# A change to a kernel

A Trainium2 kernel in raw Bass for eight cores. Each change is traced through the code before it is run; then its result is given, and at the end why.

## The inputs

From the reference program:

~~~python
kernel_name = 'mk_cond_resid_d2_seqx_r8_f7ff6c'
~~~

The reference program's inputs, by name, type and shape, before any split over the cores:

~~~text
x: float32 [128, 32, 512]
itok_B_78_3631: int32 [128]
itok_B_2_6: int32 [128]
L0_cond_log_dt: float32 [32]
L0_cond_C: float32 [32, 64, 2]
L0_cond_log_A_real: float32 [32, 64]
L0_cond_A_imag: float32 [32, 64]
L0_cond_D: float32 [32]
L1_cond_W_gate: float32 [1376, 512]
L1_cond_W_up: float32 [1376, 512]
L1_cond_W_down: float32 [512, 1376]
L1_cond_A_gate: float32 [1, 16, 16, 512]
L1_cond_B_gate: float32 [1, 16, 1376, 16]
L1_cond_A_up: float32 [1, 16, 16, 512]
L1_cond_B_up: float32 [1, 16, 1376, 16]
L1_cond_A_down: float32 [1, 16, 16, 1376]
L1_cond_B_down: float32 [1, 16, 512, 16]
~~~

## The kernel

This version passes the check below. Parts that the changes do not touch are left out, as marked.

~~~python
from contextlib import ExitStack
import concourse.bass as bass
from concourse import mybir
F32 = mybir.dt.float32
F16 = mybir.dt.float16
I32 = mybir.dt.int32
ALU = mybir.AluOpType
ACT = mybir.ActivationFunctionType
P = 128
CORES = 8
NB_ALL, NH, NL = 128, 32, 512
NB = NB_ALL // CORES
TOK = NB * NH
NST = 64
FF = 1376
R = 16
NAD = 16
KL = NL // P
FT = (FF + P - 1) // P
G4 = 4
NGRP = NB // G4
GT = G4 * NH
NPAIR = NB // 2
PT = 2 * NH
CA, CC = 16, 32
NE = CA + CC
CHUNK = 64
KZ = 2 * CHUNK + NL
STRIP = KZ - CHUNK
HG = 8
NHG = NH // HG
HQ = HG // 2
XCOL = KL * NB
S_K, S_X, S_W, S_T, S_ACT, S_T2 = 256.0, 8.0, 256.0, 4.0, 4.0, 2.0
G_SCALE = S_X * S_W
Y_SCALE = S_K * S_X
O_SCALE = S_ACT * S_W
assert S_T * S_W == 0.5 * G_SCALE and S_T2 * S_W == 0.5 * O_SCALE
TWO_PI = 6.283185307179586
PI_HI = 6.28125
PI_LO = TWO_PI - PI_HI
INV_HI = 0.15915493667125702
INV_LO = 1 / TWO_PI - INV_HI
TURN = 6.283185
# ... lines 45 to 47 left out
MAGIC = 12582912.0
EXP_C = [0.00139411, 0.00836917, 0.04166635, 0.16666505, 0.5, 1.0]
WP = 2 * KL * P
WD0 = 2 * KL * FF
NW = WD0 + FT * NL
PIECES = [(m * WP, min(WP, WD0 - m * WP)) for m in range(FT)]
PIECES += [(c, min(WP, NW - c)) for c in range(WD0, NW, WP)]
NRAW, NGU = 3, 4
EARLY = 5
SPLIT_AT = [[5], [6], [7], [8], [9], [10, 11], [12], [13], [14, 15], [16], []]
ORDER = list(range(EARLY)) + [i for s in SPLIT_AT for i in s]
assert sorted(ORDER) == list(range(len(PIECES))) and len(SPLIT_AT) == FT
C_PAR, C_D = 0, 5 * NH
C_LAG = C_D + NH
C_LPOS = C_LAG + NE
C_TMASK = C_LPOS + XCOL
C_HPI = C_TMASK + GT
C_BIAS2 = C_HPI + 1
C_SIGN = C_BIAS2 + 1
C_QUARTER = C_SIGN + 1
C_ONE = C_QUARTER + 1
C_ID = C_ONE + CA
N_SMALL = C_ID + P
NIDX = 2 + NGRP
N_INT = NB + 2 * NIDX
PASSES = ((0, 0), (1, 0), (0, 1))
NEARLY = 3
BANKS = ((0, 1), (2, 3), (6, 7), (5, 4))
WARM = 28
AHEAD = 8
DOWN_BANK = (4, 0, 1, 2, 3)
AD_BEFORE = (7, 8, 9)
AD_PARTS = ((0, 1), (2, 3), (4, 5), (6, 7), (8, 9), (10,))
def build(nc, small, ints, xr, xa, wall, a_tab, b_tab, ad_tab, bd_tab, out):
    ctx = ExitStack()
    with ctx:
        def sb(name, shape, dt):
            return ctx.enter_context(nc.sbuf_tensor(name, shape, dt))
        def sem(name):
            return ctx.enter_context(nc.semaphore(name))
        kd = nc.dram_tensor("kd", [NHG * 2, KZ * HG], F16, kind="Internal").ap()
# ... lines 89 to 100 left out
        stage = sb("stage", [P, 2 * 2 * 2 * FF], F16)
# ... lines 102 to 112 left out
        XR = NH * 4 * NB * 2
        xr_hl = early[:, 0:2 * XR].rearrange("p (e h n) -> p e h n", e=2, h=NH)
        xr_h, xr_l = xr_hl[:, 0], xr_hl[:, 1]
# ... lines 116 to 119 left out
        o1 = 2 * FT * TOK
        sg = early[:, o1:o1 + 4 * TOK].bitcast(F32).rearrange("p (s n) -> p s n", s=2)
        kd_zeros = tf[0:2 * NHG].rearrange("p q n -> p (q n)").bitcast(F16)[:, 0:(P - 1) * HG]
        xr_raw = stage[0:CHUNK, 0:2 * XR].bitcast(F32)
        b_dense = stage[:, :].rearrange("p (s e f) -> p s e f", s=2, e=2)
        ad_rows = stage[:, 0:4 * FF].bitcast(F32).rearrange("p (i n) -> p i n", i=2)
        bd_raw = stage[:, 4 * FF:4 * FF + 2 * NGRP * NL].bitcast(F32).rearrange("p (q n) -> p q n", q=NGRP)
# ... lines 127 to 133 left out
        kt = bp[:].rearrange("p j g f -> p (j g f)").bitcast(F32)
        kt0 = [0]
        A_RAW = 2 * 2 * NL
        def table(n):
            kt0[0] += HG * n
            assert kt0[0] <= NPAIR * FF - A_RAW
            return kt[:, kt0[0] - HG * n:kt0[0]].rearrange("p (h n) -> p h n", h=HG)
        theta, turns, sin_t, mag = [[table(NE) for _ in range(NHG)] for _ in range(4)]
        cos_t, g1, g2 = [[table(CA) for _ in range(NHG)] for _ in range(3)]
        fac2 = [table(CC) for _ in range(NHG)]
        a_rows = kt[:, NPAIR * FF - A_RAW:].rearrange("p (i n) -> p i n", i=2)
        FAC1, FAC2 = slice(0, CA), slice(CA, NE)
        c0 = [0]
        def col(n=NH):
            c0[0] += n
            assert c0[0] <= 62 * NH
            return chain[:, c0[0] - n:c0[0]]
# ... lines 151 to 154 left out
        lags = small_sb[:, C_LAG:C_LPOS]
# ... lines 156 to 164 left out
        eg_k, eg_r, eg_p, u3, eg_o, t_im = [col() for _ in range(6)]
        d_re, d_im, den, u1, u2, a_re2 = [col() for _ in range(6)]
# ... lines 167 to 172 left out
        def term(x4, o, i):
            return x4[:, (2 * o + i) * NH:(2 * o + i + 1) * NH]
        ps = ctx.enter_context(nc.psum_tensor("ps", [P, 8, 512], F32))
        K_BANK = (0, 1, 2, 3)
        Y_BANK = (6, 4, 6, 4)
        A_BANK = (4, 0)
        DOWN_AFTER = [max(m for m in range(FT) if DOWN_BANK[k] in BANKS[m % len(BANKS)]) for k in range(2)]
        T_BANK, T2_BANK = 4, 5
        HALVES = (slice(0, NHG // 2), slice(NHG // 2, NHG))
        T2_AFTER = max(m for m in range(FT) if T2_BANK in BANKS[m % len(BANKS)])
        s_par, s_small, s_gbd = [sem(n) for n in ("parameters_in", "small_in", "bd_in")]
        s_ga, s_gad = [[sem(f"{n}_in{i}") for i in range(2)] for n in ("a", "ad")]
        s_xa = [sem(f"x_in{g}") for g in range(NHG)]
        s_xr = [sem(f"xr_in{i}") for i in range(NHG)]
        s_w = [sem(f"w_in{i}") for i in range(NRAW)]
        s_gb = [sem(f"b_in{i}") for i in range(2)]
        s_idx, s_zero, s_issued = sem("idx_ready"), sem("zeros_ready"), sem("gather_issued")
        s_v, s_a = sem("vector_step"), sem("trig_ready")
        s_mag, s_exp = sem("decay_exponents_ready"), sem("decays_ready")
        s_theta, s_fac2 = sem("angles_ready"), sem("second_factors_ready")
        s_k, s_kh, s_kl = [sem(n) for n in ("kernels_summed", "kernel_high", "kernel_low")]
        s_kz = sem("kernel_zeros_stored")
        s_kw = [sem(f"kernel_stored{i}") for i in range(NHG)]
        s_strip = [sem(f"strips_in{i}") for i in range(NHG)]
        s_xrh, s_xrs, s_xrc = [sem(n) for n in ("xr_high", "xr_scaled", "xr_copied")]
        s_xrl, s_xrd = sem("xr_low"), sem("last_xr_low")
        s_y, s_ym, s_x1, s_xh, s_xl = [sem(n) for n in ("conv_done", "conv_masked", "x1_ready", "x1_high", "x1_low")]
        s_yl, s_ys = sem("conv_low_copied"), sem("conv_parts_summed")
        s_wh, s_wl = sem("w_high"), sem("w_low")
# ... lines 202 to 213 left out
        N_SMALL_DMA = 2
        B_PACKS = (3 * 4, 2 * 4)
        def fsize(m):
            return min(P, FF - m * P)
        def raw_view(i):
            n = PIECES[ORDER[i]][1]
            return wraw[:, i % NRAW, 0:n]
        def split_views(i):
            p = ORDER[i]
            c, n = PIECES[p]
            if p < FT:
                return wgu[:, p % NGU, 0, 0:n], wgu[:, p % NGU, 1, 0:n]
            return wd[:, 0, c - WD0:c - WD0 + n], wd[:, 1, c - WD0:c - WD0 + n]
        def split_count(piece):
            return ORDER.index(piece) + 1
        def conv_sums(g, e):
            banks = ps[:, Y_BANK[g]:Y_BANK[g] + 2, :].rearrange("p j (n e b) -> p (j n) e b", e=2, b=NB)
            return banks[:, :, e]
        def turned_a(i, half):
            return ps[:, A_BANK[i] + half, :].rearrange("p (k n) -> p k n", k=2)
        def a_part(e, i, half):
            return a_hl[:, e, 2 * half:2 * half + 2, 2 * i:2 * i + 2].rearrange("p k q g b r -> p k (q g b r)")
        def late_pair(blk, jq):
            return (blk * 4 + jq + 1) * 2 * FF > 2 * (NPAIR * FF - A_RAW)
        def group_x1(g):
            return x1[:, g].rearrange("p j k h b -> p (j k h b)")
        def group_xs(g, e):
            return xs[:, e, g].rearrange("p j k h b -> p (j k h b)")
        def tokens(x):
            return x.rearrange("p (h b) -> p h b", b=NB)
        def adapters(x, q):
            return tokens(x)[:, :, q * G4:(q + 1) * G4]
        def by_quads(x):
            return x.rearrange("p (g n) -> p g n", n=HQ * NB)
        def pair_t(t, ph):
            return t.rearrange("p (q f) (h b) -> p q f h b", f=2, b=2)[:, :, ph]
        def pair_cols(t, ph):
            return t.rearrange("p q (h b) -> p q h b", b=G4)[:, :, :, 2 * ph:2 * ph + 2]
        def ad_round(i):
            return range(4 * i, min(4 * i + 4, FT))
        def ad_bank(m):
            return BANKS[(AD_BEFORE[m // 4] + 2) % len(BANKS)][m % 4 // 2]
        def turned_ad(ms):
            n = len(ms) * P * 2
            return ps[0:fsize(ms[0]), ad_bank(ms[0]), 0:n].rearrange("p (q n) -> p q n", n=G4 * R)
        def ad_part(e, ms):
            return ad_hl[0:fsize(ms[0]), ms[0]:ms[-1] + 1, :, e].rearrange("p m q b r -> p (m q) (b r)")
        def kernel_store(eng, i):
            dst = bass.AP(kd.tensor, (i * 2 * KZ + P - 1) * HG, [[CC * HG, CA], [KZ * HG, 2], [1, CC * HG]])
            eng.dma_start(dst, khl[:, i].rearrange("a e c h -> a e (c h)")).then_inc(s_kw[i], 16)
        def strip_load(eng, g, e):
            src = bass.AP(kd.tensor, (g * 2 + e) * KZ * HG, [[HG, CHUNK], [1, STRIP * HG]])
            eng.dma_start(strips[g][e * CHUNK:(e + 1) * CHUNK].rearrange("p n h -> p (n h)"),
                          src).then_inc(s_strip[g], 16)
        block = ctx.enter_context(nc.Block())
        V = {}
        @block.vector
        def _(dve):
            v = nc.vector
            at = V
            def op(name, ins):
                at[name] = len(at) + 1
                ins.then_inc(s_v, 1)
            def after(name):
                dve.wait_ge(s_v, at[name])
            def bc(x, m):
                return x.unsqueeze(2).to_broadcast([x.shape[0], x.shape[1], m])
# ... lines 281 to 294 left out
            def fill():
                if between:
                    name, emit = between.pop(0)
                    if name == "c00":
                        dve.wait_ge(s_small, 16 * N_SMALL_DMA)
                    if name in needs:
                        after(needs[name])
                    op(name, emit())
# ... lines 303 to 343 left out
            def decay_step():
                name, before, emit = decay.pop(0)
                after(before)
                op(name, emit())
# ... lines 348 to 362 left out
            after("m5")
            op("t_im", stt(t_im, u2, INV_LO, t_im, ALU.mult, ALU.add))
            decay_step()
            def turn(i):
                dve.wait_ge(s_theta, i + 1)
                op(f"round_a{i}", ts(turns[i][:, :, FAC1], theta[i][:, :, FAC1], MAGIC, None, ALU.add))
                op(f"round_b{i}", ts(turns[i][:, :, FAC2], theta[i][:, :, FAC2], quarter, MAGIC, ALU.add, ALU.add))
            def fraction(i):
                after(f"round_b{i}")
                op(f"turn{i}", stt(theta[i], turns[i], MAGIC, theta[i], ALU.subtract, ALU.subtract))
            def size(i):
                after(f"turn{i}")
                op(f"size{i}", stt(turns[i][:, :, FAC1], theta[i][:, :, FAC1], -1.0, theta[i][:, :, FAC1],
                                   ALU.mult, ALU.max))
            after("t_im")
            op("s1", ts(u1, t_im, MAGIC, None, ALU.add))
            decay_step()
            after("s1")
            op("th1", stt(th1, u1, MAGIC, t_im, ALU.subtract, ALU.subtract))
            decay_step()
            after("th1")
# ... lines 384 to 393 left out
            decay_step()
            size(0)
            decay_step()
            after("a2")
            op("minus_a_re", ts(term(a4, 1, 1), are, -1.0, None, ALU.mult))
            op("den", v.reciprocal(den, u3))
            after("den")
            op("a4", tt(a4.rearrange("p (o n) -> p o n", o=4), a4.rearrange("p (o n) -> p o n", o=4),
                        den.unsqueeze(1).to_broadcast([P, 4, NH]), ALU.mult))
            assert not decay and not between
            dve.wait_ge(s_a, 2)
            after("g_exp")
            after("a4")
# ... lines 407 to 410 left out
            def two_sums(name, o, x4, x2):
                op(name + "_m", tt(m4.rearrange("p (o n) -> p o n", o=2), x4.rearrange("p (o n) -> p o n", o=2),
                                   x2.unsqueeze(1).to_broadcast([P, 2, 2 * NH]), ALU.mult))
                m = m4.rearrange("p (o i n) -> p o i n", o=2, i=2)
                after(name + "_m")
                op(name, tt(o.rearrange("p (o n) -> p o n", o=2), m[:, :, 0], m[:, :, 1], ALU.add))
# ... lines 417 to 420 left out
            def factors(i):
                hs = slice(i * HG, (i + 1) * HG)
                dve.wait_ge(s_a, 2 + 3 * (i + 1))
                after("pq")
                op(f"g1{i}", tt(g1[i], bc(coef_p[:, hs], CA), cos_t[i], ALU.mult))
                op(f"g2{i}", tt(g2[i], bc(coef_q[:, hs], CA), sin_t[i][:, :, FAC1], ALU.mult))
                dve.wait_ge(s_exp, i + 1)
                after(f"g2{i}")
                op(f"g12{i}", tt(g1[i], g1[i], g2[i], ALU.add))
                after(f"g12{i}")
                op(f"factors{i}", tt(g1[i], g1[i], mag[i][:, :, FAC1], ALU.mult))
            def kernel_low(i):
                dve.wait_ge(s_kh, i + 1)
                hi, lo = [khl[:, i, e].rearrange("a c h -> a (c h)") for e in range(2)]
                v.scalar_tensor_tensor(lo, ps[0:CA, K_BANK[i], 0:HG * CC], S_K, hi, ALU.mult,
                                       ALU.subtract).then_inc(s_kl, 1)
            def phases(i):
                turn(i)
                fraction(i)
                size(i)
            def xr_copy(q):
                if q < NHG - 1:
                    dve.wait_ge(s_xrl, q + 1)
                else:
                    dve.wait_ge(s_xrd, 1)
                heads = slice(q * HG, (q + 1) * HG)
                v.tensor_copy(xr_hl[CHUNK:P, :, heads].rearrange("p e h n -> p e (h n)"),
                              xr_hl[0:CHUNK, :, heads].rearrange("p e h n -> p e (h n)")).then_inc(s_xrc, 1)
            def xr_low(q):
                dve.wait_ge(s_xrh, q + 1)
                heads = slice(q * HG, (q + 1) * HG)
                v.scalar_tensor_tensor(xr_l[0:CHUNK, heads].rearrange("p h n -> p (h n)"),
                                       xr_raw[:, q * XR // NHG:(q + 1) * XR // NHG], S_X,
                                       xr_h[0:CHUNK, heads].rearrange("p h n -> p (h n)"),
                                       ALU.mult, ALU.subtract).then_inc(s_xrd, 1)
            factors(0)
            phases(1)
            kernel_low(0)
            phases(2)
            xr_copy(0)
            factors(1)
            phases(3)
            kernel_low(1)
            factors(2)
            factors(3)
            kernel_low(2)
            xr_copy(1)
            def w_low(i):
                hi, lo = split_views(i)
                dve.wait_ge(s_wh, i + 1)
                v.scalar_tensor_tensor(lo, raw_view(i), S_W, hi, ALU.mult, ALU.subtract).then_inc(s_wl, 1)
            def b_low(i, half):
                cols = slice(half * FF, (half + 1) * FF)
                dve.wait_ge(s_bh, i + 1)
                v.scalar_tensor_tensor(b_dense[:, i, 1, cols], b_raw[i][:, cols], S_W, b_dense[:, i, 0, cols],
                                       ALU.mult, ALU.subtract).then_inc(s_bl, 1)
            def pair_b_low(jq):
                dve.wait_ge(s_bl, 4)
                if late_pair(1, jq):
                    dve.wait_ge(s_at, 2)
                v.tensor_copy(bp[64:96, 4 + jq].rearrange("p g f -> p (g f)"),
                              b_dense[32 * jq:32 * jq + 32, 1, 1, :]).then_inc(s_pkl, 1)
            def a_low(i):
                for half in range(2):
                    dve.wait_ge(s_ah, 2 * i + half + 1)
                    v.scalar_tensor_tensor(a_part(1, i, half), turned_a(i, half), S_W, a_part(0, i, half), ALU.mult,
                                           ALU.subtract).then_inc(s_al, 1)
            def conv_add(g):
                ym = tf[:].rearrange("p q n -> p (q n)")
                ym_j = ym.rearrange("p (j k h b) -> p j k h b", j=2, k=KL, h=HQ)
                mask_h = mask[:].unsqueeze(2).to_broadcast([P, KL, HQ, NB])
                dve.wait_ge(s_y, g + 1)
                if g:
                    dve.wait_ge(s_x1, g)
                dve.wait_ge(s_yl, g + 1)
                v.scalar_tensor_tensor(ym.rearrange("p (n b) -> p n b", b=NB), conv_sums(g, 0), 1 / Y_SCALE, y_low,
                                       ALU.mult, ALU.add).then_inc(s_ys, 1)
                dve.wait_ge(s_ys, g + 1)
                for j in range(2):
                    last = v.tensor_tensor(ym_j[:, j], ym_j[:, j], mask_h, ALU.mult)
                last.then_inc(s_ym, 1)
                dve.wait_ge(s_ym, g + 1)
                dve.wait_ge(s_xa[g], 16)
                v.tensor_tensor(group_x1(g), group_x1(g), ym, ALU.add).then_inc(s_x1, 1)
            def x1_low(g):
                dve.wait_ge(s_xh, g + 1)
                v.scalar_tensor_tensor(group_xs(g, 1), group_x1(g), S_X, group_xs(g, 0), ALU.mult,
                                       ALU.subtract).then_inc(s_xl, 1)
            w_low(0)
            kernel_low(3)
            xr_low(3)
            a_low(0)
            conv_add(0)
            xr_copy(2)
            a_low(1)
            x1_low(0)
            w_low(1)
            conv_add(1)
            xr_copy(3)
            x1_low(1)
            b_low(0, 0)
            conv_add(2)
            b_low(0, 1)
            x1_low(2)
# ... lines 525 to 530 left out
            for jq in range(2):
                pair_b_low(jq)
            def masked(bank, scale, ready, done):
                dve.wait_ge(ready, 1)
                v.scalar_tensor_tensor(tf[:], ps[:, bank, :].rearrange("p (q n) -> p q n", q=NGRP), scale,
                                       tmask.unsqueeze(1).to_broadcast([P, NGRP, GT]), ALU.mult,
                                       ALU.mult).then_inc(done, 1)
# ... lines 538 to 540 left out
            def t_rows(r0, t):
                for i in range(4):
                    g, ph = i // 2, i % 2
                    v.tensor_copy(pair_t(tm[r0:r0 + 32, g], ph), pair_cols(t[32 * i:32 * i + 32], ph)).then_inc(s_tm, 1)
            v.tensor_tensor(tl[:], tf[:], th[:], ALU.subtract).then_inc(s_tl, 1)
            t_rows(64, th)
            dve.wait_ge(s_tl, 1)
# ... lines 548 to 550 left out
            def ad_low(i):
                dve.wait_ge(s_adh, i + 1)
                v.scalar_tensor_tensor(ad_part(1, AD_PARTS[i]), turned_ad(AD_PARTS[i]), S_W, ad_part(0, AD_PARTS[i]),
                                       ALU.mult, ALU.subtract).then_inc(s_adl, 1)
            def bd_low():
                dve.wait_ge(s_bdh, 1)
                v.scalar_tensor_tensor(bd_hl[:, 1], bd_raw, S_W, bd_hl[:, 0], ALU.mult, ALU.subtract).then_inc(s_bdl, 1)
            done = EARLY
            for m in range(FT):
# ... lines 560 to 566 left out
                dve.wait_ge(s_acth, m + 1)
                v.tensor_tensor(act[rows, m, 1], af[rows, m % 2], act[rows, m, 0], ALU.subtract).then_inc(s_actl, 1)
                if m in AD_BEFORE:
                    for i in range(2):
# ... lines 571 to 577 left out
            dve.wait_ge(s_t2h, 1)
            v.tensor_tensor(tl[:], tf[:], th[:], ALU.subtract).then_inc(s_t2l, 1)
            def result(k, groups, bank):
                cols = slice(groups.start * HG * NB, groups.stop * HG * NB)
                v.scalar_tensor_tensor(by_quads(out_sb[:, k * TOK:(k + 1) * TOK][:, cols]), by_quads(ps[:, bank, cols]),
                                       1 / O_SCALE, x1_k[:, 2 * groups.start:2 * groups.stop, k], ALU.mult,
                                       ALU.add).then_inc(s_o, 1)
# ... lines 585 to 591 left out
        def _(act_e):
            s = nc.scalar
            def xr_high(q):
                raw = xr_raw[:, q * XR // NHG:(q + 1) * XR // NHG]
                act_e.wait_ge(s_xr[q], 16)
                s.activation(xr_h[0:CHUNK, q * HG:(q + 1) * HG].rearrange("p h n -> p (h n)"), raw, ACT.Copy,
                             scale=S_X).then_inc(s_xrh, 1)
            def xr_scaled(q):
                raw = xr_raw[:, q * XR // NHG:(q + 1) * XR // NHG]
                act_e.wait_ge(s_xrh, q + 1)
                s.activation(raw, raw, ACT.Copy, scale=S_X).then_inc(s_xrs, 1)
            def w_high(i):
                hi, _ = split_views(i)
                p = ORDER[i]
                act_e.wait_ge(s_w[i % NRAW], 16 * (i // NRAW + 1))
                if NGU <= p < FT:
                    act_e.wait_ge(s_wu, p - NGU + 1)
                if p == FT:
                    act_e.wait_ge(s_bl, 4)
                s.activation(hi, raw_view(i), ACT.Copy, scale=S_W).then_inc(s_wh, 1)
            def sines(i):
                act_e.wait_ge(s_v, V[f"turn{i}"])
                s.activation(sin_t[i][:, :, FAC1], theta[i][:, :, FAC1], ACT.Sin, scale=-TURN).then_inc(s_a, 1)
                s.activation(sin_t[i][:, :, FAC2], theta[i][:, :, FAC2], ACT.Sin, bias=bias2,
                             scale=-TURN).then_inc(s_a, 1)
                act_e.wait_ge(s_v, V[f"size{i}"])
                s.activation(cos_t[i], turns[i][:, :, FAC1], ACT.Sin, bias=half_pi, scale=-TURN).then_inc(s_a, 1)
            def decays(i):
                act_e.wait_ge(s_mag, i + 1)
                s.activation(mag[i], mag[i], ACT.Exp).then_inc(s_exp, 1)
            def kernel_high(i):
                act_e.wait_ge(s_k, i + 1)
                s.activation(khl[:, i, 0].rearrange("a c h -> a (c h)"), ps[0:CA, K_BANK[i], 0:HG * CC], ACT.Copy,
                             scale=S_K).then_inc(s_kh, 1)
            act_e.wait_ge(s_zero, 1)
            s.activation(warm[:, 0:1], zrow[0:NH, 0:1], ACT.Sin)
            xr_high(0)
            xr_scaled(0)
            xr_high(1)
            act_e.wait_ge(s_v, V["turn_step"])
            s.activation(sin1, th1, ACT.Sin, scale=-TURN).then_inc(s_a, 1)
            s.activation(cos1, ab1, ACT.Sin, bias=half_pi, scale=-TURN).then_inc(s_a, 1)
            sines(0)
            for i in range(NHG):
                decays(i)
            s.activation(warm[:, 1:2], zrow[0:NH, 0:1], ACT.Sin)
            kernel_high(0)
            xr_scaled(1)
            sines(1)
            xr_high(2)
            sines(2)
            kernel_high(1)
            sines(3)
            act_e.wait_ge(s_kl, 2)
            kernel_store(s, 1)
            xr_high(3)
            xr_scaled(2)
            kernel_high(2)
            w_high(0)
            act_e.wait_ge(s_kl, 3)
            kernel_store(s, 2)
            kernel_high(3)
            w_high(1)
            act_e.wait_ge(s_kl, 4)
            kernel_store(s, 3)
            def b_high(i):
                act_e.wait_ge(s_gb[i], 16)
                s.activation(b_dense[:, i, 0], b_raw[i], ACT.Copy, scale=S_W).then_inc(s_bh, 1)
            def a_high(i):
                act_e.wait_ge(s_at, i + 1)
                for half in range(2):
                    s.activation(a_part(0, i, half), turned_a(i, half), ACT.Copy, scale=S_W).then_inc(s_ah, 1)
            def conv_low(g):
                act_e.wait_ge(s_y, g + 1)
                if g:
                    act_e.wait_ge(s_ys, g)
                s.activation(y_low, conv_sums(g, 1), ACT.Copy, scale=1 / Y_SCALE).then_inc(s_yl, 1)
            def x1_high(g):
                act_e.wait_ge(s_x1, g + 1)
                s.activation(group_xs(g, 0), group_x1(g), ACT.Copy, scale=S_X).then_inc(s_xh, 1)
            conv_low(0)
            for i in range(2):
                a_high(i)
            x1_high(0)
            act_e.wait_ge(s_xrl, NHG - 1)
            conv_low(1)
            act_e.wait_ge(s_xrd, 1)
            b_high(0)
            x1_high(1)
            b_high(1)
            conv_low(2)
            x1_high(2)
# ... lines 684 to 688 left out
            act_e.wait_ge(s_tf, 1)
            s.activation(th[:], tf[:], ACT.Copy).then_inc(s_th, 1)
            act_e.wait_ge(s_th, 1)
            for i in range(4):
                g, ph = i // 2, i % 2
                s.activation(pair_t(tm[0:32, g], ph), pair_cols(th[32 * i:32 * i + 32], ph),
                             ACT.Copy).then_inc(s_tm, 1)
            done = EARLY
            for m in range(FT):
# ... lines 698 to 701 left out
                s.activation(sg[rows, m % 2], ps[rows, BANKS[m % len(BANKS)][0], :], ACT.Silu,
                             scale=1 / G_SCALE).then_inc(s_sg, 1)
                act_e.wait_ge(s_af, m + 1)
                s.activation(act[rows, m, 0], af[rows, m % 2], ACT.Copy).then_inc(s_acth, 1)
                if m in AD_BEFORE:
                    i = AD_BEFORE.index(m)
                    act_e.wait_ge(s_adt, i + 1)
                    for part in AD_PARTS[2 * i:2 * i + 2]:
                        s.activation(ad_part(0, part), turned_ad(part), ACT.Copy, scale=S_W).then_inc(s_adh, 1)
                for _ in SPLIT_AT[m]:
                    w_high(done)
                    done += 1
                if m == 8:
                    act_e.wait_ge(s_gbd, 16 * NGRP)
                    act_e.wait_ge(s_ta, 1)
                    s.activation(bd_hl[:, 0], bd_raw, ACT.Copy, scale=S_W).then_inc(s_bdh, 1)
            act_e.wait_ge(s_t2f, 1)
            s.activation(th[:], tf[:], ACT.Copy).then_inc(s_t2h, 1)
        @block.tensor
        def _(pe):
            mm = nc.tensor.matmul
            def kernel_sum(i):
                pe.wait_ge(s_v, V[f"factors{i}"])
                pe.wait_ge(s_fac2, i + 1)
                for h in range(HG):
                    mm(ps[0:CA, K_BANK[i], h:HG * CC:HG], g1[i][:, h, :], fac2[i][:, h, :],
                       start=(h == 0), stop=False, skip_group_check=True)
                mm(ps[0:CA, K_BANK[i], 0:HG], onehot, d_row[:, i * HG:(i + 1) * HG],
                   start=False, stop=True, skip_group_check=True).then_inc(s_k, 1)
            def warm_up(n):
                for _ in range(n):
                    mm(ps[:, T2_BANK, 0:P], zrow[:], zrow[:], start=True, stop=True)
            kernel_sum(0)
            warm_up(WARM)
            def conv(g, heads=range(HG)):
                pe.wait_ge(s_xrc, g + 1)
                if g == 1:
                    pe.wait_ge(s_al, 2)
                if g >= 2:
                    pe.wait_ge(s_x1, g - 1)
                pe.wait_ge(s_strip[g], 32)
                for hh in heads:
                    h = g * HG + hh
                    for o in range(-1, 2 * KL - 1):
                        k0 = (o + 1) // 2
                        par = o % 2
                        ncol = NB * (KL - k0)
                        t = strips[g][:, CHUNK * (o + 1):CHUNK * (o + 1) + P, hh]
                        xc = slice(par * XCOL, par * XCOL + ncol)
                        first, final = o == -1, o == 2 * KL - 2
                        y = ps[:, Y_BANK[g] + hh // HQ, :].rearrange("p (k h e b) -> p k h e b", k=KL, h=HQ, e=2)
                        last = mm(y[:, k0:, hh % HQ], t, xr_hl[:, :, h, xc].rearrange("p e (k b) -> p k e b", b=NB),
                                  start=first, stop=final, skip_group_check=True)
                if hh == HG - 1:
                    last.then_inc(s_y, 1)
# ... lines 757 to 786 left out
            def pairs_ready(blk):
                pe.wait_ge(s_pk[blk], 16 * B_PACKS[blk])
                if blk:
                    pe.wait_ge(s_pkl, 4)
            def lora_up(m, pairs=range(NPAIR)):
                f = fsize(m)
                for g in range(2):
                    for j in pairs:
                        o = tokens(ps[0:f, BANKS[m % len(BANKS)][g], :])[:, :, 2 * j:2 * j + 2]
                        last = mm(o, bp[0:96, j, g, m * P:m * P + f],
                                  tm[0:96, g, j].rearrange("p (h b) -> p h b", b=2), start=False, stop=(j == NPAIR - 1), skip_group_check=(m < NEARLY))
                if NPAIR - 1 in pairs:
                    last.then_inc(s_gu, 1)
# ... lines 800 to 849 left out
            def turn_ad(i):
                pe.wait_ge(s_af, AD_BEFORE[i] - 1)
                if i == 0:
                    for j in range(2):
                        pe.wait_ge(s_gad[j], 16)
                for m in ad_round(i):
                    for j in range(2):
                        at = (m % 2 * 2 + j) * P
                        last = mm(ps[0:fsize(m), ad_bank(m), at:at + P], ad_rows[:, j, m * P:m * P + fsize(m)], eye,
                                  start=(m % 2 == 0 and j == 0), stop=(j == 1 and (m % 2 == 1 or m == FT - 1)),
                                  skip_group_check=True)
                last.then_inc(s_adt, 1)
# ... lines 862 to 868 left out
            def lora_down_in(m):
                kf = fsize(m)
                for q in range(NGRP):
                    cols = slice(q * GT, (q + 1) * GT)
                    for e in range(2):
                        last = mm(ps[:, T2_BANK, cols].rearrange("p (h b) -> p h b", b=G4), ad_hl[0:kf, m, q].rearrange("p e b r -> p (e b r)"),
                                  adapters(act[0:kf, m, e], q), start=(m == 0 and q == 0 and e == 0),
                                  stop=(m == FT - 1 and q == NGRP - 1 and e == 1), skip_group_check=True)
                if m == FT - 1:
                    last.then_inc(s_t2, 1)
            def down(k, m, groups=slice(0, NHG), bank=None):
                kf = fsize(m)
                w = slice(m * NL + k * P, m * NL + (k + 1) * P)
                cols = slice(groups.start * HG * NB, groups.stop * HG * NB)
                for we, ae in PASSES:
                    mm(ps[:, bank or DOWN_BANK[k], cols], wd[0:kf, we, w], act[0:kf, m, ae, cols],
                       start=(m == 0 and we == 0 and ae == 0), stop=False)
            def lora_down_out(k, groups=slice(0, NHG), bank=None):
                heads = slice(groups.start * HG, groups.stop * HG)
                for q in range(NGRP):
                    o = adapters(ps[:, bank or DOWN_BANK[k], :], q)[:, heads]
                    for be, t in ((0, th), (0, tl), (1, th)):
                        last = mm(o, bd_hl[:, be, q, k * P:(k + 1) * P],
                                  t[:, q].rearrange("p (h b) -> p h b", b=G4)[:, heads], start=False,
                                  stop=(be == 1 and q == NGRP - 1))
                last.then_inc(s_d, 1)
# ... lines 895 to 922 left out
        def _(sp):
            sp.dma_start(small_sb[:, C_PAR:C_D], small[:, C_PAR:C_D]).then_inc(s_par, 16)
            sp.dma_start(small_sb[:, C_D:], small[:, C_D:]).then_inc(s_small, 16)
            sp.dma_start(ints_sb[:], ints).then_inc(s_small, 16)
            def w_load(i):
                c, n = PIECES[ORDER[i]]
                if i >= NRAW:
                    sp.wait_ge(s_wl, i - NRAW + 1)
                sp.dma_start(raw_view(i), wall[:, c:c + n]).then_inc(s_w[i % NRAW], 16)
            for q in range(NHG):
                n = XR // NHG
                sp.dma_start(xr_raw[:, q * n:(q + 1) * n], xr[:, q * n:(q + 1) * n]).then_inc(s_xr[q], 16)
            sp.wait_ge(s_zero, 2)
            sp.dma_start(kd[:, 0:(P - 1) * HG], kd_zeros).then_inc(s_kz, 16)
            w_load(0)
            def x_load(g):
                n = HG * XCOL
                sp.dma_start(group_x1(g), xa[:, g * n:(g + 1) * n]).then_inc(s_xa[g], 16)
            for g in range(2):
                x_load(g)
            sp.wait_ge(s_kl, 1)
            kernel_store(sp, 0)
            w_load(1)
            sp.wait_ge(s_kz, 16)
            for i in range(NHG - 1):
                sp.wait_ge(s_kw[i], 16)
                strip_load(sp, i, 0)
                strip_load(sp, i, 1)
            x_load(2)
            sp.wait_ge(s_kw[NHG - 1], 16)
            sp.wait_ge(s_y, 1)
            for e in range(2):
                strip_load(sp, NHG - 1, e)
            w_load(2)
            x_load(3)
            def pair_b(blk, jq, copies):
                if late_pair(blk, jq):
                    sp.wait_ge(s_at, 2)
                rows = slice(32 * jq, 32 * jq + 32)
                for r0, e in copies:
                    sp.dma_start(bp[r0:r0 + 32, blk * 4 + jq].rearrange("p g f -> p (g f)"),
                                 b_dense[rows, blk, e, :]).then_inc(s_pk[blk], 16)
# ... lines 965 to 978 left out
            for k in range(KL - 1):
                sp.wait_ge(s_o, k + 1)
                sp.dma_start(out[k], out_sb[:, k * TOK:(k + 1) * TOK]).then_inc(s_out, 16)
            for i, groups in enumerate(HALVES):
                cols = slice(groups.start * HG * NB, groups.stop * HG * NB)
                sp.wait_ge(s_o, KL + i)
                sp.dma_start(out[KL - 1, :, cols],
                             out_sb[:, (KL - 1) * TOK:KL * TOK][:, cols]).then_inc(s_out, 16)
            sp.wait_ge(s_out, 16 * (KL + 1))
        @block.gpsimd
        def _(pool):
            g = nc.gpsimd
            g.memset(zrow[:], 0.0).then_inc(s_zero, 1)
            g.memset(kd_zeros, 0.0).then_inc(s_zero, 1)
            pool.wait_ge(s_small, 16 * N_SMALL_DMA)
            adp, base = ints_sb[:, NB:NB + NIDX], ints_sb[:, NB + NIDX:]
            g.tensor_scalar(idx[:], adp, float(R), None, ALU.mult).then_inc(s_idx, 1)
            pool.wait_ge(s_idx, 1)
            g.tensor_tensor(idx[:], idx[:], base, ALU.add).then_inc(s_idx, 1)
            pool.wait_ge(s_idx, 2)
            gathers = [0]
            def gather(dst, tab, j, s):
                gathers[0] += 1
                g.indirect_dma_start(out=dst, out_offset=None, in_=tab,
                                     in_offset=bass.IndirectOffsetOnAxis(ap=idx[:, j:j + 1], axis=0),
                                     engine_sem=s_issued).then_inc(s, 16)
            def gathers_issued():
                pool.wait_ge(s_issued, gathers[0])
            for i in range(2):
                gather(b_raw[i], b_tab, i, s_gb[i])
            gathers_issued()
            def exponents(i):
                g.tensor_tensor(mag[i], d_re[:, i * HG:(i + 1) * HG].unsqueeze(2).to_broadcast([P, HG, NE]),
                                lags.unsqueeze(1).to_broadcast([P, HG, NE]), ALU.mult).then_inc(s_mag, 1)
            def angles(i):
                g.tensor_tensor(theta[i], t_im[:, i * HG:(i + 1) * HG].unsqueeze(2).to_broadcast([P, HG, NE]),
                                lags.unsqueeze(1).to_broadcast([P, HG, NE]), ALU.mult).then_inc(s_theta, 1)
            pool.wait_ge(s_v, V["t_im"])
            angles(0)
            for i in range(NHG):
                exponents(i)
            angles(1)
            for i in range(2):
                gather(a_rows[:, i], a_tab, i, s_ga[i])
            def second_factor(i):
                gathers_issued()
                pool.wait_ge(s_exp, i + 1)
                pool.wait_ge(s_a, 2 + 3 * i + 2)
                g.tensor_tensor(fac2[i], mag[i][:, :, FAC2], sin_t[i][:, :, FAC2], ALU.mult).then_inc(s_fac2, 1)
            def xr_low(q):
                raw = xr_raw[:, q * XR // NHG:(q + 1) * XR // NHG]
                gathers_issued()
                pool.wait_ge(s_xrs, q + 1)
                g.tensor_tensor(xr_l[0:CHUNK, q * HG:(q + 1) * HG].rearrange("p h n -> p (h n)"), raw,
                                xr_h[0:CHUNK, q * HG:(q + 1) * HG].rearrange("p h n -> p (h n)"),
                                ALU.subtract).then_inc(s_xrl, 1)
            second_factor(0)
            angles(2)
            angles(3)
            xr_low(0)
            second_factor(1)
            xr_low(1)
            second_factor(2)
            second_factor(3)
            xr_low(2)
            for i in range(2):
                pool.wait_ge(s_pk[i], 16 * B_PACKS[i])
            pool.wait_ge(s_pkl, 4)
            for i in range(2):
                gather(ad_rows[:, i], ad_tab, i, s_gad[i])
# ... lines 1049 to 1051 left out
def kernel(x, itok_B_78_3631, itok_B_2_6, L0_cond_log_dt, L0_cond_C, L0_cond_log_A_real, L0_cond_A_imag, L0_cond_D,
# ... lines 1053 to 1057 left out
    def arr(a):
        return np.asarray(a)
# ... lines 1060 to 1067 left out
    a_tab = np.concatenate([arr(a)[0].reshape(NAD * R, NL) for a in (L1_cond_A_gate, L1_cond_A_up)], axis=1)
# ... lines 1069 to 1099 left out
        xr = xb.reshape(NB, NH, KL, 2, CHUNK)[..., ::-1].transpose(4, 1, 3, 2, 0).reshape(CHUNK, -1)
# ... lines 1101 to 1105 left out
    aps = {k: nc.dram_tensor(k, v.shape, mybir.dt.from_np(v.dtype), kind="ExternalInput").ap()
           for k, v in in_maps[0].items()}
    y = nc.dram_tensor("y", (KL, P, TOK), F32, kind="ExternalOutput").ap()
# ... lines 1109 to 1112 left out
~~~

## The check

Each version is built for the chip and then run in the instruction-level simulator with its race detector on. The run must end, and the outputs must be finite and agree with the reference within bounds. A version can fail by a data race, a semaphore race, a deadlock, NaN or inf, wrong values, a read of memory that it has not written, or a refusal by the build. The simulator fills memory that was never written with NaN and refuses most reads of bytes that still belong to an earlier tile.

## Change 1, to the kernel above

~~~diff
--- before.py
+++ after.py
@@ -120,7 +120,7 @@
         o1 = 2 * FT * TOK
         sg = early[:, o1:o1 + 4 * TOK].bitcast(F32).rearrange("p (s n) -> p s n", s=2)
         kd_zeros = tf[0:2 * NHG].rearrange("p q n -> p (q n)").bitcast(F16)[:, 0:(P - 1) * HG]
-        xr_raw = stage[0:CHUNK, 0:2 * XR].bitcast(F32)
+        xr_raw = stage[:, 0:2 * XR].bitcast(F32)
         b_dense = stage[:, :].rearrange("p (s e f) -> p s e f", s=2, e=2)
         ad_rows = stage[:, 0:4 * FF].bitcast(F32).rearrange("p (i n) -> p i n", i=2)
         bd_raw = stage[:, 4 * FF:4 * FF + 2 * NGRP * NL].bitcast(F32).rearrange("p (q n) -> p q n", q=NGRP)
@@ -139,6 +139,7 @@
             assert kt0[0] <= NPAIR * FF - A_RAW
             return kt[:, kt0[0] - HG * n:kt0[0]].rearrange("p (h n) -> p h n", h=HG)
         theta, turns, sin_t, mag = [[table(NE) for _ in range(NHG)] for _ in range(4)]
+        mag_all = kt[:, kt0[0] - NH * NE:kt0[0]].rearrange("p (h n) -> p h n", h=NH)
         cos_t, g1, g2 = [[table(CA) for _ in range(NHG)] for _ in range(3)]
         fac2 = [table(CC) for _ in range(NHG)]
         a_rows = kt[:, NPAIR * FF - A_RAW:].rearrange("p (i n) -> p i n", i=2)
@@ -188,14 +189,12 @@
         s_gb = [sem(f"b_in{i}") for i in range(2)]
         s_idx, s_zero, s_issued = sem("idx_ready"), sem("zeros_ready"), sem("gather_issued")
         s_v, s_a = sem("vector_step"), sem("trig_ready")
-        s_mag, s_exp = sem("decay_exponents_ready"), sem("decays_ready")
-        s_theta, s_fac2 = sem("angles_ready"), sem("second_factors_ready")
+        s_exp = sem("decays_ready")
         s_k, s_kh, s_kl = [sem(n) for n in ("kernels_summed", "kernel_high", "kernel_low")]
         s_kz = sem("kernel_zeros_stored")
         s_kw = [sem(f"kernel_stored{i}") for i in range(NHG)]
         s_strip = [sem(f"strips_in{i}") for i in range(NHG)]
-        s_xrh, s_xrs, s_xrc = [sem(n) for n in ("xr_high", "xr_scaled", "xr_copied")]
-        s_xrl, s_xrd = sem("xr_low"), sem("last_xr_low")
+        s_xrh, s_xrl = sem("xr_high"), sem("xr_low")
         s_y, s_ym, s_x1, s_xh, s_xl = [sem(n) for n in ("conv_done", "conv_masked", "x1_ready", "x1_high", "x1_low")]
         s_yl, s_ys = sem("conv_low_copied"), sem("conv_parts_summed")
         s_wh, s_wl = sem("w_high"), sem("w_low")
@@ -363,8 +362,12 @@
             after("m5")
             op("t_im", stt(t_im, u2, INV_LO, t_im, ALU.mult, ALU.add))
             decay_step()
+            def angles(i):
+                after("t_im")
+                op(f"angles{i}", tt(theta[i], bc(t_im[:, i * HG:(i + 1) * HG], NE),
+                                    lags.unsqueeze(1).to_broadcast([P, HG, NE]), ALU.mult))
             def turn(i):
-                dve.wait_ge(s_theta, i + 1)
+                after(f"angles{i}")
                 op(f"round_a{i}", ts(turns[i][:, :, FAC1], theta[i][:, :, FAC1], MAGIC, None, ALU.add))
                 op(f"round_b{i}", ts(turns[i][:, :, FAC2], theta[i][:, :, FAC2], quarter, MAGIC, ALU.add, ALU.add))
             def fraction(i):
@@ -377,6 +380,7 @@
             after("t_im")
             op("s1", ts(u1, t_im, MAGIC, None, ALU.add))
             decay_step()
+            angles(0)
             after("s1")
             op("th1", stt(th1, u1, MAGIC, t_im, ALU.subtract, ALU.subtract))
             decay_step()
@@ -394,6 +398,7 @@
             decay_step()
             size(0)
             decay_step()
+            op("exponents", tt(mag_all, bc(d_re, NE), lags.unsqueeze(1).to_broadcast([P, NH, NE]), ALU.mult))
             after("a2")
             op("minus_a_re", ts(term(a4, 1, 1), are, -1.0, None, ALU.mult))
             op("den", v.reciprocal(den, u3))
@@ -427,6 +432,7 @@
                 dve.wait_ge(s_exp, i + 1)
                 after(f"g2{i}")
                 op(f"g12{i}", tt(g1[i], g1[i], g2[i], ALU.add))
+                op(f"second_factors{i}", tt(fac2[i], mag[i][:, :, FAC2], sin_t[i][:, :, FAC2], ALU.mult))
                 after(f"g12{i}")
                 op(f"factors{i}", tt(g1[i], g1[i], mag[i][:, :, FAC1], ALU.mult))
             def kernel_low(i):
@@ -435,36 +441,29 @@
                 v.scalar_tensor_tensor(lo, ps[0:CA, K_BANK[i], 0:HG * CC], S_K, hi, ALU.mult,
                                        ALU.subtract).then_inc(s_kl, 1)
             def phases(i):
+                angles(i)
                 turn(i)
                 fraction(i)
                 size(i)
-            def xr_copy(q):
-                if q < NHG - 1:
-                    dve.wait_ge(s_xrl, q + 1)
-                else:
-                    dve.wait_ge(s_xrd, 1)
-                heads = slice(q * HG, (q + 1) * HG)
-                v.tensor_copy(xr_hl[CHUNK:P, :, heads].rearrange("p e h n -> p e (h n)"),
-                              xr_hl[0:CHUNK, :, heads].rearrange("p e h n -> p e (h n)")).then_inc(s_xrc, 1)
             def xr_low(q):
                 dve.wait_ge(s_xrh, q + 1)
                 heads = slice(q * HG, (q + 1) * HG)
-                v.scalar_tensor_tensor(xr_l[0:CHUNK, heads].rearrange("p h n -> p (h n)"),
+                v.scalar_tensor_tensor(xr_l[:, heads].rearrange("p h n -> p (h n)"),
                                        xr_raw[:, q * XR // NHG:(q + 1) * XR // NHG], S_X,
-                                       xr_h[0:CHUNK, heads].rearrange("p h n -> p (h n)"),
-                                       ALU.mult, ALU.subtract).then_inc(s_xrd, 1)
+                                       xr_h[:, heads].rearrange("p h n -> p (h n)"),
+                                       ALU.mult, ALU.subtract).then_inc(s_xrl, 1)
             factors(0)
             phases(1)
             kernel_low(0)
             phases(2)
-            xr_copy(0)
+            xr_low(0)
             factors(1)
             phases(3)
             kernel_low(1)
             factors(2)
+            xr_low(1)
+            kernel_low(2)
             factors(3)
-            kernel_low(2)
-            xr_copy(1)
             def w_low(i):
                 hi, lo = split_views(i)
                 dve.wait_ge(s_wh, i + 1)
@@ -508,15 +507,14 @@
                                        ALU.subtract).then_inc(s_xl, 1)
             w_low(0)
             kernel_low(3)
-            xr_low(3)
             a_low(0)
             conv_add(0)
-            xr_copy(2)
             a_low(1)
             x1_low(0)
+            xr_low(2)
             w_low(1)
             conv_add(1)
-            xr_copy(3)
+            xr_low(3)
             x1_low(1)
             b_low(0, 0)
             conv_add(2)
@@ -594,12 +592,8 @@
             def xr_high(q):
                 raw = xr_raw[:, q * XR // NHG:(q + 1) * XR // NHG]
                 act_e.wait_ge(s_xr[q], 16)
-                s.activation(xr_h[0:CHUNK, q * HG:(q + 1) * HG].rearrange("p h n -> p (h n)"), raw, ACT.Copy,
+                s.activation(xr_h[:, q * HG:(q + 1) * HG].rearrange("p h n -> p (h n)"), raw, ACT.Copy,
                              scale=S_X).then_inc(s_xrh, 1)
-            def xr_scaled(q):
-                raw = xr_raw[:, q * XR // NHG:(q + 1) * XR // NHG]
-                act_e.wait_ge(s_xrh, q + 1)
-                s.activation(raw, raw, ACT.Copy, scale=S_X).then_inc(s_xrs, 1)
             def w_high(i):
                 hi, _ = split_views(i)
                 p = ORDER[i]
@@ -617,7 +611,7 @@
                 act_e.wait_ge(s_v, V[f"size{i}"])
                 s.activation(cos_t[i], turns[i][:, :, FAC1], ACT.Sin, bias=half_pi, scale=-TURN).then_inc(s_a, 1)
             def decays(i):
-                act_e.wait_ge(s_mag, i + 1)
+                act_e.wait_ge(s_v, V["exponents"])
                 s.activation(mag[i], mag[i], ACT.Exp).then_inc(s_exp, 1)
             def kernel_high(i):
                 act_e.wait_ge(s_k, i + 1)
@@ -626,8 +620,6 @@
             act_e.wait_ge(s_zero, 1)
             s.activation(warm[:, 0:1], zrow[0:NH, 0:1], ACT.Sin)
             xr_high(0)
-            xr_scaled(0)
-            xr_high(1)
             act_e.wait_ge(s_v, V["turn_step"])
             s.activation(sin1, th1, ACT.Sin, scale=-TURN).then_inc(s_a, 1)
             s.activation(cos1, ab1, ACT.Sin, bias=half_pi, scale=-TURN).then_inc(s_a, 1)
@@ -635,25 +627,24 @@
             for i in range(NHG):
                 decays(i)
             s.activation(warm[:, 1:2], zrow[0:NH, 0:1], ACT.Sin)
+            xr_high(1)
+            sines(1)
             kernel_high(0)
-            xr_scaled(1)
-            sines(1)
-            xr_high(2)
             sines(2)
             kernel_high(1)
             sines(3)
             act_e.wait_ge(s_kl, 2)
             kernel_store(s, 1)
-            xr_high(3)
-            xr_scaled(2)
+            w_high(0)
             kernel_high(2)
-            w_high(0)
+            xr_high(2)
             act_e.wait_ge(s_kl, 3)
             kernel_store(s, 2)
             kernel_high(3)
-            w_high(1)
+            xr_high(3)
             act_e.wait_ge(s_kl, 4)
             kernel_store(s, 3)
+            w_high(1)
             def b_high(i):
                 act_e.wait_ge(s_gb[i], 16)
                 s.activation(b_dense[:, i, 0], b_raw[i], ACT.Copy, scale=S_W).then_inc(s_bh, 1)
@@ -673,11 +664,10 @@
             for i in range(2):
                 a_high(i)
             x1_high(0)
-            act_e.wait_ge(s_xrl, NHG - 1)
             conv_low(1)
-            act_e.wait_ge(s_xrd, 1)
+            x1_high(1)
+            act_e.wait_ge(s_xrl, NHG)
             b_high(0)
-            x1_high(1)
             b_high(1)
             conv_low(2)
             x1_high(2)
@@ -722,7 +712,6 @@
             mm = nc.tensor.matmul
             def kernel_sum(i):
                 pe.wait_ge(s_v, V[f"factors{i}"])
-                pe.wait_ge(s_fac2, i + 1)
                 for h in range(HG):
                     mm(ps[0:CA, K_BANK[i], h:HG * CC:HG], g1[i][:, h, :], fac2[i][:, h, :],
                        start=(h == 0), stop=False, skip_group_check=True)
@@ -734,7 +723,7 @@
             kernel_sum(0)
             warm_up(WARM)
             def conv(g, heads=range(HG)):
-                pe.wait_ge(s_xrc, g + 1)
+                pe.wait_ge(s_xrl, g + 1)
                 if g == 1:
                     pe.wait_ge(s_al, 2)
                 if g >= 2:
@@ -931,7 +920,8 @@
                 sp.dma_start(raw_view(i), wall[:, c:c + n]).then_inc(s_w[i % NRAW], 16)
             for q in range(NHG):
                 n = XR // NHG
-                sp.dma_start(xr_raw[:, q * n:(q + 1) * n], xr[:, q * n:(q + 1) * n]).then_inc(s_xr[q], 16)
+                src = bass.AP(xr.tensor, q * n, [[0, 2], [XR, CHUNK], [1, n]])
+                sp.dma_start(xr_raw[:, q * n:(q + 1) * n], src).then_inc(s_xr[q], 16)
             sp.wait_ge(s_zero, 2)
             sp.dma_start(kd[:, 0:(P - 1) * HG], kd_zeros).then_inc(s_kz, 16)
             w_load(0)
@@ -1005,42 +995,12 @@
             def gathers_issued():
                 pool.wait_ge(s_issued, gathers[0])
             for i in range(2):
+                gather(a_rows[:, i], a_tab, i, s_ga[i])
+            gathers_issued()
+            pool.wait_ge(s_strip[0], 32)
+            for i in range(2):
                 gather(b_raw[i], b_tab, i, s_gb[i])
             gathers_issued()
-            def exponents(i):
-                g.tensor_tensor(mag[i], d_re[:, i * HG:(i + 1) * HG].unsqueeze(2).to_broadcast([P, HG, NE]),
-                                lags.unsqueeze(1).to_broadcast([P, HG, NE]), ALU.mult).then_inc(s_mag, 1)
-            def angles(i):
-                g.tensor_tensor(theta[i], t_im[:, i * HG:(i + 1) * HG].unsqueeze(2).to_broadcast([P, HG, NE]),
-                                lags.unsqueeze(1).to_broadcast([P, HG, NE]), ALU.mult).then_inc(s_theta, 1)
-            pool.wait_ge(s_v, V["t_im"])
-            angles(0)
-            for i in range(NHG):
-                exponents(i)
-            angles(1)
-            for i in range(2):
-                gather(a_rows[:, i], a_tab, i, s_ga[i])
-            def second_factor(i):
-                gathers_issued()
-                pool.wait_ge(s_exp, i + 1)
-                pool.wait_ge(s_a, 2 + 3 * i + 2)
-                g.tensor_tensor(fac2[i], mag[i][:, :, FAC2], sin_t[i][:, :, FAC2], ALU.mult).then_inc(s_fac2, 1)
-            def xr_low(q):
-                raw = xr_raw[:, q * XR // NHG:(q + 1) * XR // NHG]
-                gathers_issued()
-                pool.wait_ge(s_xrs, q + 1)
-                g.tensor_tensor(xr_l[0:CHUNK, q * HG:(q + 1) * HG].rearrange("p h n -> p (h n)"), raw,
-                                xr_h[0:CHUNK, q * HG:(q + 1) * HG].rearrange("p h n -> p (h n)"),
-                                ALU.subtract).then_inc(s_xrl, 1)
-            second_factor(0)
-            angles(2)
-            angles(3)
-            xr_low(0)
-            second_factor(1)
-            xr_low(1)
-            second_factor(2)
-            second_factor(3)
-            xr_low(2)
             for i in range(2):
                 pool.wait_ge(s_pk[i], 16 * B_PACKS[i])
             pool.wait_ge(s_pkl, 4)
~~~

### Trace

1. The diff, hunk by hunk.
- `xr_raw` becomes `stage[:, 0:2 * XR]`, 128 partitions instead of 64.
- `mag_all` is a new view over the four `mag` tables.
- Semaphores `s_mag`, `s_theta`, `s_fac2`, `s_xrs`, `s_xrc`, `s_xrd` go; `s_exp`, `s_xrh`, `s_xrl` stay.
- Vector: `angles(i)`, one `exponents`, and `second_factors{i}` are new; `turn` waits on `angles{i}`; `phases` calls `angles`.
- Vector: `xr_copy` goes, `xr_low` covers all partitions and increments `s_xrl`; its four calls move, and `kernel_low(2)` precedes `factors(3)`.
- Scalar: `xr_high` covers 128 partitions, `xr_scaled` goes, `decays` waits on `exponents`, `xr_high`/`w_high` calls move; one wait `s_xrl, NHG` stands before `b_high(0)`.
- Tensor: `kernel_sum` loses `s_fac2`; `conv` waits on `s_xrl`.
- Sync: the xr load uses a hand-built repeating source.
- GpSimd: `a_rows` gathers first, then a wait on `s_strip[0]`, then `b_raw`; all its table and xr arithmetic goes.

2. Is `mag_all` exactly the four `mag` tables? Each table takes HG*NE = 8*48 = 384 words. The comprehension makes theta, turns, sin_t, mag in that order, so `kt0[0]` is 16*384 = 6144 when the view is formed. `kt[:, kt0[0] - NH * NE:kt0[0]]` is 4608:6144, the last four tables. Head h of `mag_all` is at 4608 + 48h, and `mag[i]` starts at 4608 + 384i, which is head 8i. The views agree and no later table overlaps.

3. Are the inputs of `exponents` complete? It reads `d_re` and `lags` with no `after` of its own. In the old code GpSimd read `d_re` after `V["t_im"]`, so the writer of `d_re` is no later than `t_im` in the count. Before `exponents`, `size(0)` waited on `turn0`, and `turn(0)` now waits on `angles0`, which follows `t_im`. The vector count has therefore passed `d_re`.
`lags` comes by the second load on `s_small`. The vector stream waits for `s_small` in `fill` when `c00` is popped. The fill calls lie in left-out lines, so whether the first precedes `angles(0)` is not seen. The end assertion `not decay and not between` only proves it by then. The printed stream switches from `fill` to `decay_step` around `t_im`, which makes an earlier pop likely. This remains a small open point.

4. `angles(i)`: `after("t_im")`, then theta[i] = t_im times lags, shapes [P, 8, 48]. `bc(t_im[:, i*HG:(i+1)*HG], NE)` gives [P, 8, 48], and the lags broadcast gives the same. Both inputs are in SBUF from partition 0, so the differing-quadrant hazard that the Trainium skill gives under VectorE does not arise. Each theta[i] is written once and then `turn(i)` waits on it.

5. Second factors. `second_factors{i}` stands after `wait_ge(s_exp, i + 1)` and after `wait_ge(s_a, 2 + 3 * (i + 1))`. For i=0 that is 5, which covers the two first sines and all three of `sines(0)`; for i=3 it is 14, all of them. `mag` FAC2 and `sin_t` FAC2 are ready. The following `after(f"g12{i}")` keeps its own count, because `at` holds the index by name. `kernel_sum` waits on `factors{i}`, a later count than `second_factors{i}` in a strict FIFO queue, so fac2 is complete for the matmuls.

6. Decays. Scalar runs `xr_high(0)`, sin1, cos1, `sines(0)`, then four `decays`, each waiting on `exponents`. Vector issues `exponents` right after `size(0)`, before its wait on `s_a, 2`. No cycle. Every `mag[i]` activation is in place on a finished product. `factors(3)` wants `s_exp` 4, which the loop gives.

7. The scalar/vector interleave by hand. Vector: factors(0), phases(1), kernel_low(0), phases(2), xr_low(0), factors(1), phases(3), kernel_low(1), factors(2), xr_low(1), kernel_low(2), factors(3). Scalar: xr_high(1), sines(1), kernel_high(0), sines(2), kernel_high(1), sines(3), wait `s_kl` 2, store 1, w_high(0), kernel_high(2).
- `kernel_low(0)` wants `s_kh` 1; scalar reaches it after `sines(1)`, whose turn1 and size1 lie in phases(1). Good.
- `factors(1)` wants `s_a` 8, from sines(1). Good.
- `kernel_low(1)` wants `s_kh` 2 behind sines(2); phases(2) is earlier, and kernel_sum(1) needs factors1, earlier.
- `kernel_low(2)`, now before factors(3), wants `s_kh` 3: that follows sines(3) (phases(3) done), `s_kl` 2 (kernel_low(1) done), w_high(0) (its load has no wait on vector), and `s_k` 3 from factors2. Nothing there needs factors(3).
- Last: kernel_high(3) needs `s_kl` 3 and factors3; kernel_low(3) follows w_low(0). w_high(0) came earlier. No loop.

8. The xr semaphores. `xr_high(q)` increments `s_xrh` in the order 0,1,2,3; `xr_low(q)` waits q+1 and increments `s_xrl` in the same order, from one engine only. `xr_low` waits on nothing but `s_xrh`. `conv(0)` needs `s_xrl` 1. `conv(2)` needs 3, and `xr_low(2)` stands after `x1_low(0)`, which needs `x1_high(0)` and conv(0) only. `conv(3)` needs 4, and `xr_low(3)` stands after `conv_add(1)`, which needs conv(1) and `conv_low(1)`. Scalar does `conv_low(1)` and `x1_high(1)` before waiting on `s_xrl` 4. `x1_high(1)` needs `s_x1` 2, given by conv_add(1). No deadlock.

9. Reuse of `stage`. `b_high(0)` writes `b_dense[:, 0, 0]`, columns 0:2752, over `xr_raw`, columns 0:8192. `act_e.wait_ge(s_xrl, NHG)` proves all four `xr_low` reads are done, and scalar's own reads are implied by them through `s_xrh`. The removed wait at `s_xrl` 3 stood before `conv_low(1)`; did `y_low` need it? `conv_low(0)` wrote the same `y_low` ahead of that wait, so it did not. `xr_raw` now also takes partitions 64:128 of `stage` early. Other printed users, `b_dense`, `ad_rows`, `bd_raw`, come later; left-out view lines could hold another, but none is shown.

10. The source AP. xr is [64, NH*2*KL*NB] = [64, 4096] fp32 and XR = 32*4*16*2 = 4096. `[[0, 2], [XR, CHUNK], [1, n]]` with n = 1024 reads rows 0..63 twice. For q=3 the offset is 3072, last index 3072 + 63*4096 + 1023 = 262143, the final element. The destination is [128, 1024], 131072 elements, same as 2*64*1024. Partition 64+r gets row r, as `xr_copy` gave. A repeated source is allowed; the Trainium skill notes that a leading zero-stride dim of 2 confines the DMA to few engines, a cost in speed. Shapes differ in rank, [2, 64, n] against [128, n]; whether the builder insists on equal shapes is not shown. This is the main refusal risk.

11. Values of the low part. Old: (raw*S_X) - hi on GpSimd; new: `raw * S_X - hi` in one vector op. S_X is 8, a power of two, so the result is the same. All partitions 0:128 of `xr_h` and `xr_l` are written before `conv` reads them.

12. GpSimd. `a_rows` is the tail of `kt`, outside the tables by the assertion, and is gathered earlier than before. `gathers_issued` then waits 2 and later 4, increments from one sequence. The `s_strip[0]` wait needs kernel_store 0 and `s_kz`, neither of which waits on a later GpSimd step. `b_raw` was gathered at the start before; now it is later, and its only printed consumer waits on `s_gb[i]`. Could something use `b_raw` bytes in between? Its declaration is left out. The explicit wait on the first strips suggests pacing or protecting; later writers already had to follow `b_low`. No fault is visible.

13. Weighing. All dependencies moved from GpSimd to Vector have a counted wait, no cycle appears, and the arithmetic is unchanged. The riskiest new access is the repeating xr load into 128 partitions of `stage`, closed for reuse by `act_e.wait_ge(s_xrl, NHG)` and in bounds by the count above; its rank mismatch and the unseen `s_small` wait before `lags` stay as small risks. The forecast is a pass.

Verdict before the run: it passes the check (chance of passing: 85 in 100).

### Result

The version passed the check. It also gave the right result on a Trainium2 chip.

## Why change 1 passed

A near version deadlocked:

~~~text
DeadlockException: Deadlock detected!
simulate(): machine quiescent with 43 timeline(s) still parked — deadlock:
  core 0 I-1012: parked on SemWait { wait: SyncWait { sync_type: semaphore, id: 144, ant_name: Some("x1_low"), wait_mode: sem_ge_imm, wait_value: Some(2), wait_reg: None }, receive_overhead_ns: 29 }
  core 0 I-1029: parked on DeviceAcq
~~~

From that version to this one:

~~~diff
--- before.py
+++ after.py
@@ -515,6 +515,6 @@
             w_low(1)
             conv_add(1)
+            xr_low(3)
             x1_low(1)
-            xr_low(3)
             b_low(0, 0)
             conv_add(2)
@@ -666,7 +666,7 @@
             x1_high(0)
             conv_low(1)
+            x1_high(1)
             act_e.wait_ge(s_xrl, NHG)
             b_high(0)
-            x1_high(1)
             b_high(1)
             conv_low(2)
~~~

The place where it could most easily have broken is the tail of the new `s_xrl` chain between Scalar and Vector. Scalar holds `b_high(0)` behind `act_e.wait_ge(s_xrl, NHG)`, that is 4, because `b_dense` and `xr_raw` share `stage`. The fourth increment comes from `xr_low(3)` on Vector.

In the near version Vector ran `x1_low(1)` before `xr_low(3)`, and Scalar reached that wait before `x1_high(1)`. `x1_low(1)` waits for `s_xh` 2, which `x1_high(1)` gives. `x1_high(1)` stood behind `s_xrl` 4, and `xr_low(3)` stood behind `x1_low(1)`: a cycle across two in-order queues. The message names an instruction parked on `x1_low` at value 2, which is `s_xl` after `x1_low(1)`. That instruction is a likely downstream victim; the message does not print the cycle itself.

Here `x1_high(1)` comes before the wait and needs only `conv_add(1)` and what precedes it, and `xr_low(3)` comes before `x1_low(1)`. By the code either move alone opens this cycle (not run). The rule comes from the code: a wait must not stand ahead, on its queue, of an instruction that its own increment depends on.

The trace in hindsight. The forecast was right. Step 8 decided it: it places `x1_high(1)` before the wait for `s_xrl` 4.

False words:
- Step 1, "its four calls move": Vector had one `xr_low` call before, `xr_low(3)`.
- Step 3, "the second load on `s_small`": `lags` comes by the first of the two; the second loads `ints_sb`.
- Step 3, "The printed stream switches from `fill`": no call of `fill` is printed.
- Step 4, "Each theta[i] is written once": `fraction(i)` writes `theta[i]` again, in place.
- Step 6, "right after `size(0)`": a `decay_step()` stands between.
- Step 8, "needs `x1_high(0)` and conv(0) only": `x1_high(0)` also stands behind two `a_high` calls that wait on `s_at`.
- Step 11, "hi on GpSimd": for groups 0 to 2 only the subtraction was there, and the product came from `xr_scaled` on Scalar; group 3 was already one Vector operation.
- Step 12, "its only printed consumer": `b_low` also reads `b_raw`, behind `s_bh`.

The result settles the rank doubt of step 10 and the `lags` doubt of step 3. Steps 3, 9 and 12 leaned on left-out lines.

To carry over. When work moves between engines and a wait for its last count guards reused memory, check that nothing queued behind that wait is needed by an instruction queued ahead of the last increment.
